# A change to a kernel

A Trainium2 kernel in raw Bass for eight cores. Each change is traced through the code before it is run; then its result is given, and at the end why.

## The inputs

From the reference program:

~~~python
kernel_name = 'mk_seq_postln_d1_jaxref_2048_572356'
def setup_inputs(seed: int = 0):
    np.random.seed(seed)
    _w = jnp.asarray
    def _L0_attn_setup():
        import jax, jax.numpy as jnp
        import numpy as np
        D_MODEL = 2048
        NHEAD = 16
        LN_EPS = 1e-05
        key = jax.random.key(seed)
        ks = jax.random.split(key, 6)
        scale = 1.0 / np.sqrt(D_MODEL)
        return {'x': jax.random.normal(ks[0], (4, 4096, D_MODEL), dtype=jnp.float32), 'Wq': jax.random.normal(ks[1], (D_MODEL, D_MODEL), dtype=jnp.float32) * scale, 'Wv': jax.random.normal(ks[2], (D_MODEL, D_MODEL), dtype=jnp.float32) * scale, 'Wg': jax.random.normal(ks[3], (D_MODEL, D_MODEL), dtype=jnp.float32) * scale, 'Wo': jax.random.normal(ks[4], (D_MODEL, D_MODEL), dtype=jnp.float32) * scale, 'beta': jnp.full((NHEAD,), -0.2, dtype=jnp.float32), 'ln_g': jnp.ones((D_MODEL,), dtype=jnp.float32), 'ln_b': jnp.zeros((D_MODEL,), dtype=jnp.float32)}
    _L0_attn_in = _L0_attn_setup()
    def _L0_ffn_setup():
        import jax, jax.numpy as jnp
        import numpy as np
        HIDDEN = 2048
        INTER = 8192
        BATCH, LOCAL_SEQ = (2, 4096)
        key = jax.random.key(seed)
        k1, k2, k3 = jax.random.split(key, 3)
        h_shard = jax.random.normal(k1, (BATCH, LOCAL_SEQ, HIDDEN), dtype=jnp.float32)
        w_gate_up = jax.random.normal(k2, (2 * INTER, HIDDEN), dtype=jnp.float32) * 0.02
        w_down = jax.random.normal(k3, (HIDDEN, INTER), dtype=jnp.float32) * 0.02
        return {'h_shard': h_shard, 'w_gate_up': w_gate_up, 'w_down': w_down}
    _L0_ffn_in = _L0_ffn_setup()
    _d = {
        "L0_attn_x": _L0_attn_in["x"],
        "L0_attn_Wq": _L0_attn_in["Wq"],
        "L0_attn_Wv": _L0_attn_in["Wv"],
        "L0_attn_Wg": _L0_attn_in["Wg"],
        "L0_attn_Wo": _L0_attn_in["Wo"],
        "L0_attn_beta": _L0_attn_in["beta"],
        "L0_attn_ln_g": _L0_attn_in["ln_g"],
        "L0_attn_ln_b": _L0_attn_in["ln_b"],
        "L0_ffn_w_gate_up": _L0_ffn_in["w_gate_up"],
        "L0_ffn_w_down": _L0_ffn_in["w_down"],
    }
    _x0 = _d["L0_attn_x"]
    _d["L0_attn_x"] = jax.random.normal(jax.random.fold_in(jax.random.key(seed), 1), (4, 2048, 2048), dtype=_x0.dtype)
    del _x0
    return _d
~~~

## The kernel

This version passes the check below. Parts that the changes do not touch are left out, as marked.

~~~python
import contextlib
import numpy as np
import concourse.bass as bass
import concourse.mybir as mybir
from concourse.bass_utils import run_bass_kernel_spmd
F32 = mybir.dt.float32
BF16 = mybir.dt.bfloat16
AF = mybir.ActivationFunctionType
ALU = mybir.AluOpType
AX = mybir.AxisListType
AP = bass.AP
D = 2048
TOK = 1024
INTER = 8192
H = 16
KT = D // 128
NCH = TOK // 128
NT = 512
NPAIR = INTER // 128
WP = 8
NW = NPAIR // WP
EPS = 1e-5
NWARM = 14
NPAN = 3 * KT - 12
RING = 8
GURING = 4
KB = 1024
BLOCKS = [(0, 2), (2, 7), (7, 16)]
SIDE0 = [[], [(2, 3), (3, 5), (5, 7)], [(7, 9), (9, 11), (11, 13), (13, 15), (15, 16)]]
PANELS = [4, 2, 1]
def sum_count(b, side, g):
    return g // 2 + 1 + 4 * side if b == 0 else 12 + 24 * (b - 1) + 8 * side + g + 1
def bank_of(g):
    return g % 6
def panel_slot(i):
    return i % RING
def panel_count(i):
    return i // RING + 1
def unit_of(u):
    return (u % 4, u // 4) if u < 8 else (u // 2, u % 2)
def pair_done(j):
    return 4 + j + 1 if j < 4 else 2 * j + 2
def last_pieces(ci):
    whole = [(n * 512, 512, n) for n in range(4)]
    return whole if ci < NCH - 1 else whole[:3] + [(1536, 256, 3), (1792, 256, 3)]
ROW_CUTS = (0, 640, 1216, D)
def build_program():
    nc = bass.Bass("TRN2", target_bir_lowering=False)
    dram = lambda n, sh: nc.dram_tensor(n, sh, F32, kind="ExternalInput").ap()
    x_t = dram("x_t", [128, KT * TOK])
    x_loc = dram("x_loc", [TOK, D])
    x_car = dram("x_car", [TOK, D])
    cflag = dram("cflag", [1, 1])
    wq0 = dram("wq0", [128, KT * 512])
    wq12 = dram("wq12", [128, 2 * KT * 512])
    wpan = dram("wpan", [NPAN * 128, KT * 128])
    wo = dram("wo", [128, KT * D])
    wgu = dram("wgu", [NPAIR * 128, 2 * KT * 128])
    wd = dram("wd", [NW * 4 * 128, WP * 512])
    beta16 = dram("beta16", [1, H])
    lng_col = dram("lng_col", [128, KT])
    lnb_col = dram("lnb_col", [128, KT])
    out_loc = nc.dram_tensor("out_loc", [TOK, D], F32, kind="ExternalOutput").ap()
    es = contextlib.ExitStack()
    sem = lambda n: es.enter_context(nc.semaphore(n))
    small = lambda n, sh, dt: es.enter_context(nc.sbuf_tensor(n, sh, dt))
    arena = small("arena", [128, 192 * KB // 4], F32)
    base = nc.sbuf_base - 192 * KB
    RA, RB, RC, RD = base, base + 32 * KB, base + 64 * KB, base + 128 * KB
    at = lambda n, sh, dt, off: nc.alloc_sbuf_tensor_at(n, sh, dt, offset=off)
    act = at("act", [128, NCH * D], BF16, RA)
    x_f = at("x_f", [128, 2 * TOK], F32, RA)
    w_f = at("w_f", [128, 2 * 512], F32, RA + 8 * KB)
    xT = at("xT", [128, KT * TOK], BF16, RB)
    gu = at("gu", [128, GURING * 2 * D], BF16, RB)
    wo_s = at("wo_s", [128, KT * D], BF16, RC)
    xcar = at("xcar", [128, NCH * D], BF16, RC + 32 * KB)
    hbuf = at("hbuf", [128, 2 * WP * TOK], BF16, RC)
    wd_s = at("wd_s", [128, 4 * WP * 512], BF16, RC + 32 * KB)
    ring = at("ring", [128, RING * KT * 128], BF16, RD)
    part = [at("part01", [128, 16 * NT], F32, RD + 32 * KB), at("part2", [128, 8 * NT], F32, RC)]
    ring2 = at("ring2", [128, KT * 512], BF16, RC + 16 * KB)
    gate = at("gate", [128, 8 * TOK], BF16, RD + 32 * KB)
    st = at("st", [128, TOK], F32, RD + 48 * KB)
    sq = at("sq", [128, TOK], F32, RD + 52 * KB)
    s1 = at("s1", [128, TOK], F32, RD + 56 * KB)
    s2 = at("s2", [128, TOK], F32, RD + 60 * KB)
    acc = at("acc", [128, NCH * D], F32, RD)
    atmp = small("atmp", [128, 2 * TOK], F32)
    abase = nc.sbuf_base - 8 * KB
    xb = at("xb", [128, 2 * D], BF16, abase)
    xsq = at("xsq", [128, 256], F32, abase)
    sil = small("sil", [128, 2 * NT], F32)
    warm = at("warm", [128, NT], BF16, nc.sbuf_base - 4 * KB)
    wr = at("wr", [128, 128], F32, nc.sbuf_base - 4 * KB)
    junk = at("junk", [128, 2 * NT], F32, nc.sbuf_base - 4 * KB)
    ones = small("ones", [128, 128], F32)
    lng = small("lng", [128, KT], F32)
    lnb = small("lnb", [128, KT], F32)
    lam = small("lam", [128, H], F32)
    ll = small("ll", [128, H], F32)
    cfl = small("cfl", [128, 1], F32)
    rcol = small("rcol", [128, NCH], F32)
    wred = small("wred", [128, NCH * H], BF16)
    x0s = small("x0s", [128, KT], BF16)
    ecol = small("ecol", [128, H * KT], BF16)
    epsc = small("epsc", [128, 1], F32)
    bns = small("bns", [128, 2 * 24], F32)
    mv = small("mv", [128, 2 * 2], F32)
    rn = small("rn", [128, 2 * 2], F32)
    fs = small("fs", [128, 2 * 16], F32)
    fm = small("fm", [128, 2 * 2], F32)
    fv = small("fv", [128, 2], F32)
    fe = small("fe", [128, 2], F32)
    fr = small("fr", [128, 2 * 2], F32)
    P = [es.enter_context(nc.psum_tensor(f"p{i}", [128, 512], F32)) for i in range(8)]
    def act_k(k, n2=None):
        if n2 is None:
            return AP(act, k * 128, [[NCH * D, 128], [D, NCH], [1, 128]])
        return AP(act, n2 * 4 * D + k * 128, [[NCH * D, 128], [D, 4], [1, 128]])
    def as_chunks(t, width, off, n):
        return AP(t, off, [[width, 128], [128, n], [1, 128]])
    d_small = sem("d_small")
    d_h = [sem(f"d_h{k}") for k in range(2)]
    d_st = [[sem(f"d_st{b}_{i}") for i in range(len(p))] for b, p in enumerate(SIDE0)]
    d_ws = [[[sem(f"d_w{b}_{e}_{i}") for i in range(4 // PANELS[b])] for e in (1, 2)] for b in range(3)]
    d_ring = [sem(f"d_ring{i}") for i in range(RING)]
    d_car, d_wo = sem("d_car"), sem("d_wo")
    d_xr = [sem(f"d_xr{i}") for i in range(NCH)]
    d_tr = [sem(f"d_tr{i}") for i in range(NCH)]
    d_gu = [sem(f"d_gu{i}") for i in range(GURING)]
    d_wd = [sem(f"d_wd{i}") for i in range(5)]
    d_out = sem("d_out")
    s_st, s_grp, s_z, s_lst, s_wo = sem("s_st"), sem("s_grp"), sem("s_z"), sem("s_lst"), sem("s_wo")
    s_gate, s_up, s_dn = sem("s_gate"), sem("s_up"), sem("s_dn")
    s_iota, s_fsc = sem("s_iota"), sem("s_fsc")
    s_castw, s_pact, s_table = sem("s_castw"), sem("s_pact"), sem("s_table")
    s_lam, s_ll, s_wexp, s_qev, s_col = sem("s_lam"), sem("s_ll"), sem("s_wexp"), sem("s_qev"), sem("s_col")
    s_sq, s_mu, s_std, s_aff, s_gsil = sem("s_sq"), sem("s_mu"), sem("s_std"), sem("s_aff"), sem("s_gsil")
    s_std2, s_xb, s_fsil = sem("s_std2"), sem("s_xb"), sem("s_fsil")
    s_fsq, s_fstd, s_on2 = sem("s_fsq"), sem("s_fstd"), sem("s_on2")
    s_warm, s_castx, s_pdve = sem("s_warm"), sem("s_cast"), sem("s_pdve")
    s_x0, s_wmul, s_wred, s_e, s_scan = sem("s_x0"), sem("s_wmul"), sem("s_wred"), sem("s_e"), sem("s_scan")
    s_y, s_s1, s_s2, s_msq, s_var = sem("s_y"), sem("s_s1"), sem("s_s2"), sem("s_msq"), sem("s_var")
    s_rstd, s_ln1, s_ar, s_a, s_y2 = sem("s_rstd"), sem("s_ln1"), sem("s_ar"), sem("s_a"), sem("s_y2")
    s_wev, s_bn, s_mv, s_rs2, s_nm2 = sem("s_wev"), sem("s_bn"), sem("s_mv"), sem("s_rs2"), sem("s_nm2")
    s_accn, s_fh, s_dacc = sem("s_accn"), sem("s_fh"), sem("s_dacc")
    s_fsum, s_fmean, s_fvar, s_fsq5 = sem("s_fsum"), sem("s_fmean"), sem("s_fvar"), sem("s_fsq5")
    s_frs, s_fnm, s_on1 = sem("s_frs"), sem("s_fnm"), sem("s_on1")
    def part_of(side, g):
        t = part[side // 2]
        return t, (8 if side == 2 else 16) * NT, (8 * (side % 2) + g) * NT
    blk = es.enter_context(nc.Block())
    @blk.sync
    def _(sy):
        for k in range(2):
            sy.dma_start(x_f[:, k * TOK:(k + 1) * TOK], x_t[:, k * TOK:(k + 1) * TOK]).then_inc(d_h[k], 16)
        sy.wait_ge(s_st, 64)
        sy.dma_start(lam[:, :], AP(beta16.tensor, 0, [[0, 128], [1, H]])).then_inc(d_small, 16)
        sy.dma_start(cfl[:, :], AP(cflag.tensor, 0, [[0, 128], [1, 1]])).then_inc(d_small, 16)
        sy.dma_start(lng[:, :], lng_col).then_inc(d_small, 16)
        sy.dma_start(lnb[:, :], lnb_col).then_inc(d_small, 16)
        for ci in (2, 3, 0, 1, 4, 5, 6, 7):
            if ci < 4:
                sy.wait_ge(s_grp, {2: 60, 3: 64, 0: 68, 1: 72}[ci])
            elif ci == 4:
                sy.wait_ge(s_y2, 12)
            elif ci == 5:
                sy.wait_ge(s_y2, 16)
            sy.dma_start(acc[:, ci * D:(ci + 1) * D],
                         x_loc[ci * 128:(ci + 1) * 128, :]).then_inc(d_xr[ci], 16)
        for c in range(NCH):
            sy.wait_ge(s_wo, 4 * (c + 1))
            sy.wait_ge(s_xb, c + 1)
            sy.dma_start_transpose(AP(act, c * D, [[NCH * D, 128], [128, KT], [1, 128]]),
                                   xb[:, (c % 2) * D:(c % 2 + 1) * D]).then_inc(d_tr[c], 16)
        for ci in range(NCH):
            for e in range(2):
                sy.wait_ge(s_on1, 2 * ci + e + 1)
                sy.dma_start(out_loc[ci * 128:(ci + 1) * 128, ROW_CUTS[e]:ROW_CUTS[e + 1]],
                             acc[:, ci * D + ROW_CUTS[e]:ci * D + ROW_CUTS[e + 1]]).then_inc(d_out, 16)
        sy.wait_ge(d_out, 16 * 3 * NCH)
    @blk.gpsimd
    def _(g):
        def startup(b, i):
            k0, k1 = SIDE0[b][i]
            g.dma_start(xT[:, k0 * TOK:k1 * TOK], x_t[:, k0 * TOK:k1 * TOK]).then_inc(d_st[b][i], 16)
            g.dma_start(ring[:, k0 * 512:k1 * 512], wq0[:, k0 * 512:k1 * 512]).then_inc(d_st[b][i], 16)
        def other_side(b, side, i):
            k0, k1 = BLOCKS[b]
            n = PANELS[b] * (k1 - k0) * 128
            o = k0 * 512 + i * n
            dst = ring[:, KT * 512 + o:KT * 512 + o + n] if side == 1 else ring2[:, o:o + n]
            src = wq12[:, (side - 1) * KT * 512 + o:(side - 1) * KT * 512 + o + n]
            g.dma_start(dst, src).then_inc(d_ws[b][side - 1][i], 16)
        def panel(i):
            s = panel_slot(i)
            if i >= 8:
                g.wait_ge(s_grp, 2 * (i - 8) + 2)
            else:
                g.wait_ge(s_st, 56 if i < 4 else 64)
            g.dma_start(ring[:, s * D:(s + 1) * D],
                        wpan[i * 128:(i + 1) * 128, :]).then_inc(d_ring[s], 16)
        def carry(c):
            g.dma_start(xcar[:, c * D:(c + 1) * D],
                        x_car[c * 128:(c + 1) * 128, :]).then_inc(d_car, 16)
        for b in range(3):
            for i in range(len(SIDE0[b])):
                startup(b, i)
            for side in (1, 2):
                for i in range(4 // PANELS[b]):
                    other_side(b, side, i)
            if b == 0:
                g.iota(rcol[:, :], [[-128, NCH]], base=TOK - 1, channel_multiplier=-1,
                       allow_small_or_imprecise_dtypes=True)
                g.memset(epsc[:, :], EPS).then_inc(s_iota, 1)
        g.memset(fs[:, :], 0.0).then_inc(s_fsc, 1)
        g.wait_ge(s_fsc, 1)
        for m in range(2):
            g.memset(fs[:, m * 16 + 15:m * 16 + 16], EPS * D * D).then_inc(s_fsc, 1)
        g.memset(ones[:, :], 1.0).then_inc(s_iota, 1)
        for i in range(4):
            panel(i)
        for c in range(4):
            carry(c)
        panel(4)
        for c in range(4, NCH):
            carry(c)
        for i in range(5, NPAN):
            panel(i)
            if i % 2 == 1:
                k = (i - 5) // 2
                if k == 0:
                    g.wait_ge(s_pdve, sum_count(2, 2, 7))
                if k == 8:
                    g.wait_ge(s_z, 2)
                g.dma_start(wo_s[:, k * D:(k + 1) * D], wo[:, k * D:(k + 1) * D]).then_inc(d_wo, 16)
        g.wait_ge(s_grp, 72)
        for j in range(NPAIR):
            if j >= GURING:
# ... lines 241 to 243 left out
            if j >= WP and j % 2 == 0:
                si = (j - WP) // 2
                if si == 0:
                    g.wait_ge(s_wo, 32)
                if si >= 4:
                    g.wait_ge(s_dn, 8 * (si - 4) + 8)
                g.dma_start(wd_s[:, (si % 4) * WP * 512:(si % 4 + 1) * WP * 512],
                            wd[si * 128:(si + 1) * 128, :]).then_inc(d_wd[si % 4], 16)
        for n in (0, 1, 3, 2):
# ... lines 253 to 257 left out
            else:
                g.wait_ge(s_up, pair_done(60))
                g.dma_start(gu[:, 0:WP * 512],
                            wd[si * 128:(si + 1) * 128, :]).then_inc(d_wd[4], 16)
    @blk.tensor
    def _(t):
        t.wait_ge(s_warm, 1)
        for _ in range(NWARM):
            t.matmul(P[7][:, :], warm[:, 0:128], warm[:, :], start=True, stop=True)
        def startup_mm(b, side, g, k):
            p, n2 = g // 2, g % 2
            k0, k1 = BLOCKS[b]
            if side == 0:
                w = ring[:, k * 512 + p * 128:k * 512 + (p + 1) * 128]
            else:
                o = k0 * 512 + (p * (k1 - k0) + k - k0) * 128
                w = ring[:, KT * 512 + o:KT * 512 + o + 128] if side == 1 else ring2[:, o:o + 128]
            return t.matmul(P[g][:, :], w, xT[:, k * TOK + n2 * NT:k * TOK + (n2 + 1) * NT],
                            start=(k == k0), stop=(k == k1 - 1))
        def startup_bank(b, side, g):
            if side == 0 and b == 0:
                return
            b0, side0 = (b, side - 1) if side else (b - 1, 2)
            if b0 == 0 and g % 2:
                t.wait_ge(s_pact, g // 2 + 1 + 4 * side0)
            else:
                t.wait_ge(s_pdve, sum_count(b0, side0, g))
        for b in range(3):
            for k in range(*BLOCKS[b]):
# ... lines 287 to 292 left out
                for g in ([0, 2, 4, 6, 1, 3, 5, 7] if k == 0 else range(8)):
# ... lines 294 to 298 left out
                    if k == BLOCKS[b][1] - 1:
                        mm.then_inc(s_st, 1)
            for side in (1, 2):
                for g in range(8):
# ... lines 303 to 305 left out
                    for k in range(*BLOCKS[b]):
                        mm = startup_mm(b, side, g, k)
                    mm.then_inc(s_st, 1)
        def panel_mm(i, g, n2, k):
            s = panel_slot(i)
            return t.matmul(P[bank_of(g)][:, :],
                            ring[:, s * D + k * 128:s * D + (k + 1) * 128],
                            xT[:, k * TOK + n2 * NT:k * TOK + (n2 + 1) * NT],
                            start=(k == 0), stop=(k == KT - 1))
        def panel_group(i, g, n2):
            for k in range(KT):
                mm = panel_mm(i, g, n2, k)
            mm.then_inc(s_grp, 1)
        def bank_free(g):
            old = g - 6
            if old < 0:
                t.wait_ge(s_pdve, sum_count(2, 2, g))
            elif old < 8:
                t.wait_ge(s_qev, old + 1)
            elif old < 40:
                t.wait_ge(s_scan, 2 * ((old - 8) // 2) + (2 if old % 2 == 0 else 1))
            else:
                t.wait_ge(s_gsil, old - 40 + 1)
        for i in range(4):
            t.wait_ge(d_ring[panel_slot(i)], 16 * panel_count(i))
            for n2 in range(2):
# ... lines 332 to 337 left out
                t.wait_ge(s_wred, 1)
                t.wait_ge(s_pdve, sum_count(2, 2, 6))
                for k in range(KT):
                    mm = panel_mm(i, g, n2, k)
                    dt = 8 * n2 + k // 2
                    if k == KT - 1:
                        mm.then_inc(s_grp, 1)
                    for c in range(4 * (k % 2), 4 * (k % 2) + 4):
                        z = t.matmul(P[6][:, dt * H:(dt + 1) * H],
                                     xcar[:, c * D + dt * 128:c * D + (dt + 1) * 128],
                                     wred[:, c * H:(c + 1) * H],
                                     start=(c == 0), stop=(c == NCH - 1))
                z.then_inc(s_z, 1)
        for h in range(H):
            i = 4 + h
            t.wait_ge(d_ring[panel_slot(i)], 16 * panel_count(i))
            for e in range(2):
                g = 8 + 2 * h + e
                bank_free(g)
                if e == 1:
                    t.wait_ge(s_col, h + 1)
                panel_group(i, g, 1 - e)
        for dt in range(KT):
            i = 20 + dt
            t.wait_ge(d_ring[panel_slot(i)], 16 * panel_count(i))
            for e in range(2):
                g = 40 + 2 * dt + e
                bank_free(g)
                if dt == 0 and e == 1:
                    t.wait_ge(s_col, H + 1)
                panel_group(i, g, 1 - e)
            if dt in (1, 2):
                f = dt - 1
                if f == 0:
                    t.wait_ge(s_iota, 2)
                    t.wait_ge(s_pdve, sum_count(2, 2, 7))
                    t.wait_ge(s_e, H)
                    t.wait_ge(s_s1, H)
                    t.wait_ge(s_s2, H - 1)
                else:
                    t.wait_ge(s_mu, 1)
                    t.wait_ge(s_var, 1)
                t.matmul(P[6][:, :], ones[:, :], s1[:, f * NT:(f + 1) * NT], start=True, stop=True)
                t.matmul(P[7][:, :], ones[:, :], s2[:, f * NT:(f + 1) * NT],
                         start=True, stop=True).then_inc(s_lst, 1)
        def wo_mm(ci, n, k):
            return t.matmul(P[(4 * ci + n) % 8][:, :],
                            act[:, ci * D + k * 128:ci * D + (k + 1) * 128],
                            wo_s[:, k * D + n * 512:k * D + (n + 1) * 512],
                            start=(k == 0), stop=(k == KT - 1))
        t.wait_ge(d_wo, 16 * KT)
        for n in range(4):
            t.wait_ge(s_gsil, [27, 28, 29, 30][n])
            for k in range(KT - 1):
                t.wait_ge(s_y2, k + 1)
                wo_mm(0, n, k)
        t.wait_ge(s_y2, KT)
        for n in range(4):
            wo_mm(0, n, KT - 1).then_inc(s_wo, 1)
        for ci in range(1, NCH):
            for n in range(4):
                idx = 4 * ci + n
                if idx >= 8:
                    t.wait_ge(s_wev, idx - 7)
                elif idx == 6:
                    t.wait_ge(s_mu, 2)
                    t.wait_ge(s_var, 2)
                for k in range(KT):
                    mm = wo_mm(ci, n, k)
                mm.then_inc(s_wo, 1)
        def unit(u):
            j, n2 = unit_of(u)
            off = (j % GURING) * 2 * D
            gb, ub = P[u % 2], P[2 + u % 2]
            t.wait_ge(d_gu[j % GURING], 16 * (j // GURING + 1))
            if u == 0 or u == 4:
                for c in range(u, u + 4):
                    t.wait_ge(d_tr[c], 16)
            if u < 2:
                t.wait_ge(s_wev, 25 + u)
            else:
                t.wait_ge(s_fsil, u - 1)
            for k in range(KT):
                mm = t.matmul(gb[:, :], gu[:, off + k * 128:off + (k + 1) * 128],
                              AP(act, n2 * 4 * D + k * 128, [[NCH * D, 128], [D, 4], [1, 128]]),
                              start=(k == 0), stop=(k == KT - 1))
            mm.then_inc(s_gate, 1)
# ... lines 425 to 428 left out
            for k in range(KT):
                mm = t.matmul(ub[:, :], gu[:, off + D + k * 128:off + D + (k + 1) * 128],
                              AP(act, n2 * 4 * D + k * 128, [[NCH * D, 128], [D, 4], [1, 128]]),
                              start=(k == 0), stop=(k == KT - 1))
            mm.then_inc(s_up, 1)
        def down_mm(w, q, ci, kk, rhs):
            hoff = (w % 2) * WP * TOK + kk * TOK + ci * 128
            return t.matmul(P[4 + q % 4][:, :], hbuf[:, hoff:hoff + 128], rhs,
                            start=(kk == 0), stop=(kk == WP - 1))
# ... lines 438 to 461 left out
        def last_rhs(n, kk, c0, cw):
            if n == 3:
                return gu[:, kk * 512 + c0 % 512:kk * 512 + c0 % 512 + cw]
            return wd_s[:, n * WP * 512 + kk * 512:n * WP * 512 + (kk + 1) * 512]
# ... lines 466 to 479 left out
    def _(sc):
        for k in range(2):
            sc.dma_start(w_f[:, k * 512:(k + 1) * 512], wq0[:, k * 512:(k + 1) * 512]).then_inc(d_h[k], 16)
        sc.wait_ge(s_warm, 1)
        sc.activation(junk[:, 512:513], warm[:, 0:1], AF.Copy).then_inc(s_table, 1)
        for k in range(2):
            sc.wait_ge(d_h[k], 32)
            sc.activation(ring[:, k * 512:(k + 1) * 512], w_f[:, k * 512:(k + 1) * 512],
                          AF.Copy).then_inc(s_castw, 1)
        for side in range(3):
            for g in range(1, 8, 2):
                sc.wait_ge(s_st, 8 * side + g + 1)
                pt, _, off = part_of(side, g)
                sc.activation(pt[:, off:off + NT], P[g][:, :], AF.Copy).then_inc(s_pact, 1)
        sc.wait_ge(d_small, 64)
        sc.activation(lam[:, :], lam[:, :], AF.Sigmoid).then_inc(s_lam, 1)
        sc.wait_ge(s_lam, 1)
        sc.activation(ll[:, :], lam[:, :], AF.Ln).then_inc(s_ll, 1)
        for g in range(8):
            if g == 2:
                sc.wait_ge(s_wmul, 1)
                sc.activation(wr[:, :], wr[:, :], AF.Exp).then_inc(s_wexp, 1)
            dt, n2 = 12 + g // 2, g % 2
            sc.wait_ge(s_grp, g + 1)
            sc.activation(act_k(dt, n2), as_chunks(P[bank_of(g)], 512, 0, 4), AF.Copy).then_inc(s_qev, 1)
        def column(h):
            if h == 0:
                sc.wait_ge(s_grp, 7)
            else:
                sc.wait_ge(s_grp, 8 + 2 * h)
            if h < H:
                sc.wait_ge(s_e, h + 1)
            col = AP(xT, 0, [[KT * TOK, 128], [TOK, KT]])
            src = ecol[:, h * KT:(h + 1) * KT] if h < H else x0s[:, :]
            sc.activation(col, src, AF.Copy).then_inc(s_col, 1)
        def square(h):
            sc.wait_ge(s_y, h + 1)
            if h >= 2:
                sc.wait_ge(s_s2, h - 1)
            dst = s2 if h == 0 else sq
            sc.activation(as_chunks(dst, TOK, 0, NCH), act_k(h), AF.Square).then_inc(s_sq, 1)
        for h in range(H):
            column(h)
            if h >= 2:
                square(h - 2)
        square(H - 2)
        column(H)
        square(H - 1)
        def silu(dt):
            for e in range(2):
                gi, n2 = 2 * dt + e, 1 - e
                if dt >= 8:
                    sc.wait_ge(s_y2, dt - 7)
                sc.wait_ge(s_grp, 40 + gi + 1)
                off = (dt % 8) * TOK + n2 * NT
                sc.activation(gate[:, off:off + NT], P[bank_of(40 + gi)][:, :],
                              AF.Silu).then_inc(s_gsil, 1)
        def mean_and_std(f):
            sl = slice(f * NT, (f + 1) * NT)
            sc.wait_ge(s_lst, f + 1)
            sc.activation(s1[:, sl], P[6][:, :], AF.Copy, scale=1.0 / D).then_inc(s_mu, 1)
            sc.wait_ge(s_var, f + 1)
            sc.activation(s2[:, sl], s2[:, sl], AF.Sqrt, bias=epsc[:, 0:1]).then_inc(s_std, 1)
        def affine(k):
            sc.wait_ge(s_a, k + 1)
            if k >= 2:
                sc.wait_ge(s_y2, k - 1)
            dst = st if k % 2 == 0 else sq
            sc.activation(dst[:, :], atmp[:, (k % 2) * TOK:(k % 2 + 1) * TOK], AF.Identity,
                          scale=lng[:, k:k + 1], bias=lnb[:, k:k + 1]).then_inc(s_aff, 1)
        sc.wait_ge(s_iota, 1)
        silu(0)
        silu(1)
        mean_and_std(0)
        silu(2)
        mean_and_std(1)
        silu(3)
        for dt in range(4, KT):
            for k in ([2 * dt - 8, 2 * dt - 7] if dt < 8 else [dt]):
                affine(k)
            silu(dt)
        def ln2(c):
            m = (c % 2) * 2
            sc.wait_ge(s_mv, c + 1)
            sc.activation(rn[:, m:m + 1], mv[:, m + 1:m + 2], AF.Sqrt,
                          bias=epsc[:, 0:1]).then_inc(s_std2, 1)
            sc.wait_ge(s_nm2, c + 1)
            if c >= 2:
                sc.wait_ge(d_tr[c - 2], 16)
            sc.activation(xb[:, (c % 2) * D:(c % 2 + 1) * D], acc[:, c * D:(c + 1) * D], AF.Identity,
                          scale=rn[:, m:m + 1], bias=rn[:, m + 1:m + 2]).then_inc(s_xb, 1)
        def ffn_silu(u):
            sc.wait_ge(s_gate, u + 1)
            if u >= 2:
                sc.wait_ge(s_fh, u - 1)
            sc.activation(sil[:, (u % 2) * NT:(u % 2 + 1) * NT], P[u % 2][:, :],
                          AF.Silu).then_inc(s_fsil, 1)
        for c in range(NCH):
# ... lines 578 to 581 left out
        for ci in range(NCH):
            m = ci % 2
            for n, (c0, cw, _) in enumerate(last_pieces(ci)[:4]):
# ... lines 585 to 588 left out
                if 4 * ci + n >= 2:
                    sc.wait_ge(s_fsq, 4 * ci + n - 1)
                sc.activation(junk[:, (n % 2) * NT:(n % 2) * NT + cw],
                              acc[:, ci * D + c0:ci * D + c0 + cw], AF.Square, scale=float(D) ** 0.5,
                              accum_out=fs[:, m * 16 + 8 + n:m * 16 + 9 + n]).then_inc(s_fsq, 1)
            sc.wait_ge(s_fvar, ci + 1)
            sc.activation(fr[:, 2 * m:2 * m + 1], fv[:, m:m + 1], AF.Sqrt,
                          scale=-1.0 / (D * D)).then_inc(s_fstd, 1)
            sc.wait_ge(s_fnm, ci + 1)
            sl = slice(ci * D + ROW_CUTS[2], (ci + 1) * D)
            sc.activation(acc[:, sl], acc[:, sl], AF.Identity, scale=fr[:, 2 * m:2 * m + 1],
                          bias=fr[:, 2 * m + 1:2 * m + 2]).then_inc(s_on2, 1)
            sc.wait_ge(s_on2, ci + 1)
            sc.dma_start(out_loc[ci * 128:(ci + 1) * 128, ROW_CUTS[2]:D], acc[:, sl]).then_inc(d_out, 16)
    @blk.vector
    def _(v):
        v.memset(warm[:, :], 0.0).then_inc(s_warm, 1)
        for k in range(2):
            v.wait_ge(d_h[k], 32)
            for n2 in range(2):
                o = k * TOK + n2 * NT
                v.tensor_copy(xT[:, o:o + NT], x_f[:, o:o + NT]).then_inc(s_castx, 1)
        for side in range(3):
            for g in range(0, 8, 2):
                v.wait_ge(s_st, 8 * side + g + 1)
                pt, _, off = part_of(side, g)
                v.tensor_copy(pt[:, off:off + NT], P[g][:, :]).then_inc(s_pdve, 1)
        for b in range(1, 3):
            for side in range(3):
                for g in range(8):
                    pt, width, off = part_of(side, g)
                    v.wait_ge(s_st, 24 * b + 8 * side + g + 1)
                    if b == 1:
                        if g % 2:
                            v.wait_ge(s_pact, 4 * side + g // 2 + 1)
                        else:
                            v.wait_ge(s_pdve, sum_count(0, side, g))
                        v.tensor_add(pt[:, off:off + NT], P[g][:, :],
                                     pt[:, off:off + NT]).then_inc(s_pdve, 1)
                    else:
                        v.wait_ge(s_pdve, sum_count(1, side, g))
                        v.tensor_add(act_k(4 * side + g // 2, g % 2), as_chunks(P[g], NT, 0, 4),
                                     as_chunks(pt, width, off, 4)).then_inc(s_pdve, 1)
        v.wait_ge(s_ll, 1)
        v.wait_ge(s_iota, 1)
        for c in range(NCH):
            op = v.tensor_scalar_mul(wr[:, c * H:(c + 1) * H], ll[:, :], rcol[:, c:c + 1])
# ... lines 636 to 641 left out
        v.wait_ge(s_castx, 4)
        v.tensor_copy(x0s[:, :], AP(xT, 0, [[KT * TOK, 128], [TOK, KT]])).then_inc(s_x0, 1)
        v.wait_ge(s_x0, 1)
        v.wait_ge(s_z, 2)
        for h in range(H):
            v.scalar_tensor_tensor(ecol[:, h * KT:(h + 1) * KT],
                                   AP(P[6], h, [[512, 128], [H, KT]]), lam[:, h:h + 1],
                                   x0s[:, :], ALU.mult, ALU.add).then_inc(s_e, 1)
        v.wait_ge(s_qev, 8)
        v.wait_ge(s_pdve, sum_count(2, 2, 7))
        for h in range(H):
            decay = AP(lam, h, [[H, 128], [0, NT]])
            v.wait_ge(s_grp, 8 + 2 * h + 2)
            if h:
                v.wait_ge(s_y, h)
            v.tensor_tensor_scan(st[:, 0:NT], decay, P[bank_of(8 + 2 * h + 1)][:, :], 0.0,
                                 ALU.mult, ALU.add).then_inc(s_scan, 1)
            v.wait_ge(s_scan, 2 * h + 1)
            v.tensor_tensor_scan(st[:, NT:TOK], decay, P[bank_of(8 + 2 * h)][:, :],
                                 st[:, NT - 1:NT], ALU.mult, ALU.add).then_inc(s_scan, 1)
            v.wait_ge(s_scan, 2 * h + 2)
            v.tensor_mul(act_k(h), act_k(h), as_chunks(st, TOK, 0, NCH)).then_inc(s_y, 1)
            v.wait_ge(s_y, h + 1)
            if h == 0:
                v.tensor_copy(as_chunks(s1, TOK, 0, NCH), act_k(h)).then_inc(s_s1, 1)
            else:
                v.wait_ge(s_s1, h)
                v.tensor_add(as_chunks(s1, TOK, 0, NCH), as_chunks(s1, TOK, 0, NCH),
                             act_k(h)).then_inc(s_s1, 1)
            if h >= 2:
                v.wait_ge(s_sq, h)
                if h >= 3:
                    v.wait_ge(s_s2, h - 2)
                v.tensor_add(s2[:, :], s2[:, :], sq[:, :]).then_inc(s_s2, 1)
        v.wait_ge(s_sq, H)
        v.wait_ge(s_s2, H - 2)
        v.tensor_add(s2[:, :], s2[:, :], sq[:, :]).then_inc(s_s2, 1)
        for f in range(2):
            sl = slice(f * NT, (f + 1) * NT)
            v.wait_ge(s_mu, f + 1)
            v.tensor_mul(st[:, sl], s1[:, sl], s1[:, sl]).then_inc(s_msq, 1)
            v.wait_ge(s_msq, f + 1)
            v.scalar_tensor_tensor(s2[:, sl], P[7][:, :], 1.0 / D, st[:, sl],
                                   ALU.mult, ALU.subtract).then_inc(s_var, 1)
            v.wait_ge(s_std, f + 1)
            v.reciprocal(s2[:, sl], s2[:, sl]).then_inc(s_rstd, 1)
            v.wait_ge(s_rstd, f + 1)
            v.scalar_tensor_tensor(s1[:, sl], s1[:, sl], -1.0, s2[:, sl],
                                   ALU.mult, ALU.mult).then_inc(s_ln1, 1)
        v.wait_ge(s_ln1, 2)
        def normalise(k):
            if k >= 2:
                v.wait_ge(s_aff, k - 1)
            a = as_chunks(atmp, 2 * TOK, (k % 2) * TOK, NCH)
            v.tensor_mul(a, act_k(k), as_chunks(s2, TOK, 0, NCH)).then_inc(s_ar, 1)
            v.wait_ge(s_ar, k + 1)
            v.tensor_add(a, a, as_chunks(s1, TOK, 0, NCH)).then_inc(s_a, 1)
        normalise(0)
        for k in range(KT):
            if k + 1 < KT:
                normalise(k + 1)
            v.wait_ge(s_aff, k + 1)
            v.wait_ge(s_gsil, 2 * k + 2)
            src = st if k % 2 == 0 else sq
            v.tensor_mul(act_k(k), as_chunks(src, TOK, 0, NCH),
                         as_chunks(gate, 8 * TOK, (k % 8) * TOK, NCH)).then_inc(s_y2, 1)
        for ci in range(NCH):
            m = ci % 2
            v.wait_ge(d_xr[ci], 16)
            for n in range(4):
                idx = 4 * ci + n
                sl = acc[:, ci * D + n * 512:ci * D + (n + 1) * 512]
                v.wait_ge(s_wo, idx + 1)
                v.tensor_add(sl, P[idx % 8][:, :], sl).then_inc(s_wev, 1)
                v.wait_ge(s_wev, idx + 1)
                v.bn_stats(bns[:, m * 24 + n * 6:m * 24 + n * 6 + 6], sl).then_inc(s_bn, 1)
            v.wait_ge(s_bn, 4 * ci + 4)
            if ci >= 2:
                v.wait_ge(s_std2, ci - 1)
            v.bn_aggr(mv[:, 2 * m:2 * m + 2], bns[:, m * 24:m * 24 + 24]).then_inc(s_mv, 1)
            v.wait_ge(s_std2, ci + 1)
            v.reciprocal(rn[:, 2 * m:2 * m + 1], rn[:, 2 * m:2 * m + 1]).then_inc(s_rs2, 1)
            v.wait_ge(s_rs2, ci + 1)
            v.scalar_tensor_tensor(rn[:, 2 * m + 1:2 * m + 2], mv[:, 2 * m:2 * m + 1], -1.0,
                                   rn[:, 2 * m:2 * m + 1], ALU.mult, ALU.mult).then_inc(s_nm2, 1)
            v.wait_ge(s_xb, ci + 1)
            v.wait_ge(s_nm2, ci + 1)
            v.tensor_scalar(acc[:, ci * D:(ci + 1) * D], acc[:, ci * D:(ci + 1) * D],
                            rn[:, 2 * m:2 * m + 1], rn[:, 2 * m + 1:2 * m + 2],
                            ALU.mult, ALU.add).then_inc(s_accn, 1)
        def down_sum(q, old, ci, n):
            sl = acc[:, ci * D + n * 512:ci * D + (n + 1) * 512]
            v.wait_ge(s_dn, q + 1)
            if q < 32:
                v.wait_ge(s_accn, NCH)
            else:
                v.wait_ge(s_dacc, old + 1)
            v.tensor_add(sl, sl, P[4 + q % 4][:, :]).then_inc(s_dacc, 1)
        for w in range(NW):
            for jj in range(WP):
                for e in range(2):
# ... lines 743 to 746 left out
                    if u == 0:
                        v.wait_ge(s_wo, 32)
                    v.wait_ge(s_up, u + 1)
                    v.wait_ge(s_fsil, u + 1)
# ... lines 751 to 759 left out
        for ci in range(NCH):
# ... lines 761 to 777 left out
            v.tensor_reduce(fm[:, 2 * m:2 * m + 2], AP(fs, m * 16, [[32, 128], [8, 2], [1, 8]]),
                            AX.X, ALU.add).then_inc(s_fsum, 1)
            v.wait_ge(s_fsum, ci + 1)
            v.scalar_tensor_tensor(fv[:, m:m + 1], fm[:, 2 * m:2 * m + 1], fm[:, 2 * m:2 * m + 1],
                                   fm[:, 2 * m + 1:2 * m + 2], ALU.mult, ALU.subtract).then_inc(s_fvar, 1)
            v.tensor_scalar_mul(fe[:, m:m + 1], fm[:, 2 * m:2 * m + 1], 1.0 / D).then_inc(s_fmean, 1)
            v.wait_ge(s_fstd, ci + 1)
            v.reciprocal(fr[:, 2 * m:2 * m + 1], fr[:, 2 * m:2 * m + 1]).then_inc(s_frs, 1)
            v.wait_ge(s_frs, ci + 1)
            v.wait_ge(s_fmean, ci + 1)
            v.scalar_tensor_tensor(fr[:, 2 * m + 1:2 * m + 2], fe[:, m:m + 1], -1.0,
                                   fr[:, 2 * m:2 * m + 1], ALU.mult, ALU.mult).then_inc(s_fnm, 1)
            for e in range(2):
                sl = acc[:, ci * D + ROW_CUTS[e]:ci * D + ROW_CUTS[e + 1]]
                v.tensor_scalar(sl, sl, fe[:, m:m + 1], fr[:, 2 * m:2 * m + 1],
                                ALU.subtract, ALU.mult).then_inc(s_on1, 1)
    es.close()
    return nc
_NC_CACHE = {}
def _get_nc():
    if "nc" not in _NC_CACHE:
        _NC_CACHE["nc"] = build_program()
    return _NC_CACHE["nc"]
def _panels(w, width):
    K, N = w.shape
    return w.reshape(K // 128, 128, N // width, width).transpose(2, 1, 0, 3).reshape(
        (N // width) * 128, (K // 128) * width)
# ... lines 805 to 833 left out
def kernel(L0_attn_x, L0_attn_Wq, L0_attn_Wv, L0_attn_Wg, L0_attn_Wo,
           L0_attn_beta, L0_attn_ln_g, L0_attn_ln_b,
           L0_ffn_w_gate_up, L0_ffn_w_down):
    B, S, _ = L0_attn_x.shape
# ... lines 838 to 851 left out
~~~

## The check

Each version is built for the chip and then run in the instruction-level simulator with its race detector on. The run must end, and the outputs must be finite and agree with the reference within bounds. A version can fail by a data race, a semaphore race, a deadlock, NaN or inf, wrong values, a read of memory that it has not written, or a refusal by the build. The simulator fills memory that was never written with NaN and refuses most reads of bytes that still belong to an earlier tile.

## Change 1, to the kernel above

~~~diff
--- before.py
+++ after.py
@@ -60,6 +60,7 @@
     beta16 = dram("beta16", [1, H])
     lng_col = dram("lng_col", [128, KT])
     lnb_col = dram("lnb_col", [128, KT])
+    ln1_row = nc.dram_tensor("ln1_row", [2, TOK], F32).ap()
     out_loc = nc.dram_tensor("out_loc", [TOK, D], F32, kind="ExternalOutput").ap()
     es = contextlib.ExitStack()
     sem = lambda n: es.enter_context(nc.semaphore(n))
@@ -93,8 +94,15 @@
     sil = small("sil", [128, 2 * NT], F32)
     warm = at("warm", [128, NT], BF16, nc.sbuf_base - 4 * KB)
     wr = at("wr", [128, 128], F32, nc.sbuf_base - 4 * KB)
+    sbase = nc.sbuf_base - 4 * KB
+    red = at("red", [128, 64], F32, sbase)
+    gat = at("gat", [32, 4 * 64], F32, sbase + 256)
+    tot = at("tot", [32, 64], F32, sbase + 1280)
+    lnm = at("lnm", [32, 64], F32, sbase + 1536)
+    lnv = at("lnv", [32, 64], F32, sbase + 1792)
+    lns = at("lns", [32, 64], F32, sbase + 2048)
+    lnt = at("lnt", [32, 64], F32, sbase + 2304)
     junk = at("junk", [128, 2 * NT], F32, nc.sbuf_base - 4 * KB)
-    ones = small("ones", [128, 128], F32)
     lng = small("lng", [128, KT], F32)
     lnb = small("lnb", [128, KT], F32)
     lam = small("lam", [128, H], F32)
@@ -126,23 +134,26 @@
     d_ws = [[[sem(f"d_w{b}_{e}_{i}") for i in range(4 // PANELS[b])] for e in (1, 2)] for b in range(3)]
     d_ring = [sem(f"d_ring{i}") for i in range(RING)]
     d_car, d_wo = sem("d_car"), sem("d_wo")
+    d_gat, d_lnw, d_lnb = sem("d_gat"), sem("d_lnw"), sem("d_lnb")
     d_xr = [sem(f"d_xr{i}") for i in range(NCH)]
     d_tr = [sem(f"d_tr{i}") for i in range(NCH)]
     d_gu = [sem(f"d_gu{i}") for i in range(GURING)]
     d_wd = [sem(f"d_wd{i}") for i in range(5)]
     d_out = sem("d_out")
-    s_st, s_grp, s_z, s_lst, s_wo = sem("s_st"), sem("s_grp"), sem("s_z"), sem("s_lst"), sem("s_wo")
+    s_st, s_grp, s_z, s_wo = sem("s_st"), sem("s_grp"), sem("s_z"), sem("s_wo")
     s_gate, s_up, s_dn = sem("s_gate"), sem("s_up"), sem("s_dn")
     s_iota, s_fsc = sem("s_iota"), sem("s_fsc")
     s_castw, s_pact, s_table = sem("s_castw"), sem("s_pact"), sem("s_table")
     s_lam, s_ll, s_wexp, s_qev, s_col = sem("s_lam"), sem("s_ll"), sem("s_wexp"), sem("s_qev"), sem("s_col")
-    s_sq, s_mu, s_std, s_aff, s_gsil = sem("s_sq"), sem("s_mu"), sem("s_std"), sem("s_aff"), sem("s_gsil")
+    s_sq, s_std, s_aff, s_gsil = sem("s_sq"), sem("s_std"), sem("s_aff"), sem("s_gsil")
     s_std2, s_xb, s_fsil = sem("s_std2"), sem("s_xb"), sem("s_fsil")
     s_fsq, s_fstd, s_on2 = sem("s_fsq"), sem("s_fstd"), sem("s_on2")
     s_warm, s_castx, s_pdve = sem("s_warm"), sem("s_cast"), sem("s_pdve")
     s_x0, s_wmul, s_wred, s_e, s_scan = sem("s_x0"), sem("s_wmul"), sem("s_wred"), sem("s_e"), sem("s_scan")
     s_y, s_s1, s_s2, s_msq, s_var = sem("s_y"), sem("s_s1"), sem("s_s2"), sem("s_msq"), sem("s_var")
+    s_trn, s_red, s_tot, s_mean = sem("s_trn"), sem("s_red"), sem("s_tot"), sem("s_mean")
     s_rstd, s_ln1, s_ar, s_a, s_y2 = sem("s_rstd"), sem("s_ln1"), sem("s_ar"), sem("s_a"), sem("s_y2")
+    s_lnt = sem("s_lnt")
     s_wev, s_bn, s_mv, s_rs2, s_nm2 = sem("s_wev"), sem("s_bn"), sem("s_mv"), sem("s_rs2"), sem("s_nm2")
     s_accn, s_fh, s_dacc = sem("s_accn"), sem("s_fh"), sem("s_dacc")
     s_fsum, s_fmean, s_fvar, s_fsq5 = sem("s_fsum"), sem("s_fmean"), sem("s_fvar"), sem("s_fsq5")
@@ -160,6 +171,15 @@
         sy.dma_start(cfl[:, :], AP(cflag.tensor, 0, [[0, 128], [1, 1]])).then_inc(d_small, 16)
         sy.dma_start(lng[:, :], lng_col).then_inc(d_small, 16)
         sy.dma_start(lnb[:, :], lnb_col).then_inc(d_small, 16)
+        sy.wait_ge(s_red, 2)
+        for e in range(4):
+            sy.dma_start(gat[:, e * 64:(e + 1) * 64], red[32 * e:32 * e + 32, :]).then_inc(d_gat, 16)
+        sy.wait_ge(s_lnt, 1)
+        sy.dma_start(AP(ln1_row.tensor, 0, [[32, 32], [TOK, 2], [1, 32]]),
+                     AP(lnt, 0, [[64, 32], [32, 2], [1, 32]])).then_inc(d_lnw, 16)
+        sy.wait_ge(d_lnw, 16)
+        for t1, e in ((s2, 1), (s1, 0)):
+            sy.dma_start(t1[:, :], AP(ln1_row.tensor, e * TOK, [[0, 128], [1, TOK]])).then_inc(d_lnb, 16)
         for ci in (2, 3, 0, 1, 4, 5, 6, 7):
             if ci < 4:
                 sy.wait_ge(s_grp, {2: 60, 3: 64, 0: 68, 1: 72}[ci])
@@ -218,7 +238,6 @@
         g.wait_ge(s_fsc, 1)
         for m in range(2):
             g.memset(fs[:, m * 16 + 15:m * 16 + 16], EPS * D * D).then_inc(s_fsc, 1)
-        g.memset(ones[:, :], 1.0).then_inc(s_iota, 1)
         for i in range(4):
             panel(i)
         for c in range(4):
@@ -366,20 +385,6 @@
                 if dt == 0 and e == 1:
                     t.wait_ge(s_col, H + 1)
                 panel_group(i, g, 1 - e)
-            if dt in (1, 2):
-                f = dt - 1
-                if f == 0:
-                    t.wait_ge(s_iota, 2)
-                    t.wait_ge(s_pdve, sum_count(2, 2, 7))
-                    t.wait_ge(s_e, H)
-                    t.wait_ge(s_s1, H)
-                    t.wait_ge(s_s2, H - 1)
-                else:
-                    t.wait_ge(s_mu, 1)
-                    t.wait_ge(s_var, 1)
-                t.matmul(P[6][:, :], ones[:, :], s1[:, f * NT:(f + 1) * NT], start=True, stop=True)
-                t.matmul(P[7][:, :], ones[:, :], s2[:, f * NT:(f + 1) * NT],
-                         start=True, stop=True).then_inc(s_lst, 1)
         def wo_mm(ci, n, k):
             return t.matmul(P[(4 * ci + n) % 8][:, :],
                             act[:, ci * D + k * 128:ci * D + (k + 1) * 128],
@@ -400,8 +405,9 @@
                 if idx >= 8:
                     t.wait_ge(s_wev, idx - 7)
                 elif idx == 6:
-                    t.wait_ge(s_mu, 2)
-                    t.wait_ge(s_var, 2)
+                    t.wait_ge(s_e, H)
+                elif idx == 7:
+                    t.wait_ge(s_pdve, sum_count(2, 2, 7))
                 for k in range(KT):
                     mm = wo_mm(ci, n, k)
                 mm.then_inc(s_wo, 1)
@@ -534,12 +540,6 @@
                 off = (dt % 8) * TOK + n2 * NT
                 sc.activation(gate[:, off:off + NT], P[bank_of(40 + gi)][:, :],
                               AF.Silu).then_inc(s_gsil, 1)
-        def mean_and_std(f):
-            sl = slice(f * NT, (f + 1) * NT)
-            sc.wait_ge(s_lst, f + 1)
-            sc.activation(s1[:, sl], P[6][:, :], AF.Copy, scale=1.0 / D).then_inc(s_mu, 1)
-            sc.wait_ge(s_var, f + 1)
-            sc.activation(s2[:, sl], s2[:, sl], AF.Sqrt, bias=epsc[:, 0:1]).then_inc(s_std, 1)
         def affine(k):
             sc.wait_ge(s_a, k + 1)
             if k >= 2:
@@ -549,11 +549,10 @@
                           scale=lng[:, k:k + 1], bias=lnb[:, k:k + 1]).then_inc(s_aff, 1)
         sc.wait_ge(s_iota, 1)
         silu(0)
-        silu(1)
-        mean_and_std(0)
-        silu(2)
-        mean_and_std(1)
-        silu(3)
+        sc.wait_ge(s_var, 1)
+        sc.activation(lnv[:, 32:64], lnv[:, 0:32], AF.Sqrt, bias=epsc[0:32, 0:1]).then_inc(s_std, 1)
+        for dt in (1, 2, 3):
+            silu(dt)
         for dt in range(4, KT):
             for k in ([2 * dt - 8, 2 * dt - 7] if dt < 8 else [dt]):
                 affine(k)
@@ -676,19 +675,30 @@
         v.wait_ge(s_sq, H)
         v.wait_ge(s_s2, H - 2)
         v.tensor_add(s2[:, :], s2[:, :], sq[:, :]).then_inc(s_s2, 1)
-        for f in range(2):
-            sl = slice(f * NT, (f + 1) * NT)
-            v.wait_ge(s_mu, f + 1)
-            v.tensor_mul(st[:, sl], s1[:, sl], s1[:, sl]).then_inc(s_msq, 1)
-            v.wait_ge(s_msq, f + 1)
-            v.scalar_tensor_tensor(s2[:, sl], P[7][:, :], 1.0 / D, st[:, sl],
-                                   ALU.mult, ALU.subtract).then_inc(s_var, 1)
-            v.wait_ge(s_std, f + 1)
-            v.reciprocal(s2[:, sl], s2[:, sl]).then_inc(s_rstd, 1)
-            v.wait_ge(s_rstd, f + 1)
-            v.scalar_tensor_tensor(s1[:, sl], s1[:, sl], -1.0, s2[:, sl],
-                                   ALU.mult, ALU.mult).then_inc(s_ln1, 1)
-        v.wait_ge(s_ln1, 2)
+        v.wait_ge(s_s1, H)
+        v.transpose(atmp[:, 0:TOK], s1[:, :]).then_inc(s_trn, 1)
+        v.wait_ge(s_s2, H - 1)
+        v.transpose(atmp[:, TOK:2 * TOK], s2[:, :]).then_inc(s_trn, 1)
+        for e in range(2):
+            v.wait_ge(s_trn, e + 1)
+            v.tensor_reduce(red[:, e * 32:(e + 1) * 32], AP(atmp, e * TOK, [[2 * TOK, 128], [32, 32], [1, 32]]),
+                            AX.X, ALU.add).then_inc(s_red, 1)
+        v.wait_ge(d_gat, 64)
+        v.tensor_reduce(tot[:, :], AP(gat, 0, [[256, 32], [1, 64], [64, 4]]), AX.X, ALU.add).then_inc(s_tot, 1)
+        v.wait_ge(s_tot, 1)
+        v.tensor_scalar_mul(lnm[:, :], tot[:, :], 1.0 / D).then_inc(s_mean, 1)
+        v.wait_ge(s_mean, 1)
+        v.tensor_mul(tot[:, 0:32], lnm[:, 0:32], lnm[:, 0:32]).then_inc(s_msq, 1)
+        v.wait_ge(s_msq, 1)
+        v.tensor_sub(lnv[:, 0:32], lnm[:, 32:64], tot[:, 0:32]).then_inc(s_var, 1)
+        v.wait_ge(s_std, 1)
+        v.reciprocal(lns[:, 32:64], lnv[:, 32:64]).then_inc(s_rstd, 1)
+        v.wait_ge(s_rstd, 1)
+        v.scalar_tensor_tensor(lns[:, 0:32], lnm[:, 0:32], -1.0, lns[:, 32:64],
+                               ALU.mult, ALU.mult).then_inc(s_ln1, 1)
+        v.wait_ge(s_ln1, 1)
+        v.transpose(lnt[:, :], lns[:, :]).then_inc(s_lnt, 1)
+        v.wait_ge(d_lnb, 32)
         def normalise(k):
             if k >= 2:
                 v.wait_ge(s_aff, k - 1)
~~~

### Trace

1. The hunks in order.
- `ln1_row`: a new DRAM tensor [2, 1024] F32 with no `kind`.
- `red`, `gat`, `tot`, `lnm`, `lnv`, `lns`, `lnt` laid at `sbase`, over `sil`/`warm`/`wr`/`junk`; `ones` removed.
- Semaphores: `s_lst` and `s_mu` removed; `d_gat`, `d_lnw`, `d_lnb`, `s_trn`, `s_red`, `s_tot`, `s_mean`, `s_lnt` added.
- Sync: four SBUF-to-SBUF gathers, one store to `ln1_row`, two broadcast loads into `s2` and `s1`, all before the `x_loc` loads.
- GpSimd: the memset of `ones` and its `s_iota` increment removed.
- PE: the statistics matmuls into P[6] and P[7] removed; the waits before idx 6 and 7 of `wo_mm` changed.
- ScalarE: `mean_and_std` replaced by one Sqrt on `lnv`.
- VectorE: statistics by transpose, reduce, gather, reduce, transpose.

2. Space. `sil` is 2*512*4 = 4096 bytes. Offsets from `sbase`: `red` 0–256, `gat` 256–1280, `tot` 1280–1536, `lnm` –1792, `lnv` –2048, `lns` –2304, `lnt` –2560. None overlap and all fit in 4096. `ones` frees 512 bytes. `junk` still uses `nc.sbuf_base - 4 * KB` after `warm` and `wr` used the same expression, so it too lands on `sil`.

3. Who else owns those bytes? `warm` (0–1024) is read by the first PE matmuls and the ScalarE table touch; `junk[:, 512:513]` is byte 2048. PE and ScalarE increments that VectorE waits on (`s_st`, `s_sq`) come long after both. `wr` (0–512) feeds `wred`; PE waits `s_wred` 1, increments `s_z`, and VectorE waits `s_z` 2 before the ecol loop, hence before `red` is written. The later owner is `sil`: `ffn_silu(0)` waits `s_gate` 1, which follows the Wo matmuls, which need `s_y2` 16, which follows VectorE's `v.wait_ge(d_lnb, 32)`. Sync issued those loads only after `d_lnw` 16, so `lnt` has been read by then. Closed.

4. Transposes. `v.wait_ge(s_s1, H)`: `s_s1` gets one increment per h, 16. `s_s2` gets h = 2..15, 14, plus the final one, 15 = `H - 1`. Both meet their waits. The Trainium skill (VectorE page) says the DVE transpose works in independent 32×32 blocks, so atmp[32a+i, 32b+j] = s1[32a+j, 32b+i]. Is a full 128×128 transpose needed? The reduce over `[32, 32], [1, 32]` gives red[32a+i, b] = sum over j of s1[32a+j, 32b+i]: the partial sum of token 32b+i over quadrant a. Block form is exactly what is required. Columns 32–63 hold the same for `s2`. F32 is 4 bytes; the skill states no dtype limit for this transpose, which leaves a small residue.

5. Gather. Sync waits `s_red` 2, then gat[i, 64a+c] = red[32a+i, c]. All four DMAs share `d_gat`; the only wait is the full 64, so an early partial count cannot satisfy it. The reduce `[[256, 32], [1, 64], [64, 4]]` yields tot[i, c] = sum over a. Row length 256 matches `gat`'s 4*64. With 16 chunks already summed in `s1`, the total covers 2048 features.

6. Small arithmetic. `lnm` = tot/2048 (`s_tot` waited). `tot[:, 0:32]` is overwritten by mean² only after `s_mean`. `lnv[:, 0:32]` = E[x²] − mean², after `s_msq`. ScalarE waits `s_var` 1 and writes `lnv[:, 32:64]` = sqrt(var+eps); `epsc[0:32]` is ready because `sc.wait_ge(s_iota, 1)` still precedes it. VectorE waits `s_std` 1 and forms the reciprocal in `lns[:, 32:64]`, waits `s_rstd`, then −mean·rstd in `lns[:, 0:32]`, waits `s_ln1`. The same-engine read-after-write hazard named by the Trainium skill is covered by a wait at each link. Every input starts on partition 0, so two-input instructions stay in one quadrant.

7. Second transpose and the store. lnt[b, i] = shift of token 32b+i; lnt[b, 32+i] = rstd. Destination `[[32, 32], [TOK, 2], [1, 32]]` puts e=0 at 32b+i and e=1 at 1024+32b+i. First: b=0, tokens 0–31; middle: b=16, 512–543; last: b=31, 992–1023. The source `[[64, 32], [32, 2], [1, 32]]` steps partitions only in dim 0. Loads: `(s2, 1)` takes rstd, `(s1, 0)` takes the shift. `normalise` computes act·s2 + s1, so the roles match the old ones. The DRAM read follows `sy.wait_ge(d_lnw, 16)`, the completion wait the Trainium skill's DMA page requires. The repeated partition step 0 is on the source side. `d_lnb` is waited at its full 32.

8. Overwrites of `s1`/`s2` by DMA: their last readers are the two transposes; `s_red` 2 follows `s_trn` 2, and sync waited it. `atmp`: `normalise(0)` overwrites what the reduces read; VectorE's own `d_gat` wait comes after sync's `s_red` wait, so the reads are complete. Another tenant, `xb`, is written late.

9. `st` was formerly touched in the variance stage. `affine(0)` writes `st` after `s_a` 1; its last reader, the h=15 multiply, is covered by `v.wait_ge(s_y, h + 1)`. `affine(1)` writes `sq` after `s_a` 2; the last sq read is covered by `s_s2` 15.

10. PE banks. P[6] was last used for z, read by the ecol operations: idx 6 waits `s_e` 16. P[7] was last read at count 12+24+16+8 = 60: idx 7 waits `sum_count(2, 2, 7)` = 60. Were the dropped waits covering P[4] and P[5]? Their last panel groups are g=70 and 71, `s_gsil` 31 and 32; `t.wait_ge(s_y2, KT)` follows VectorE's `s_gsil` 32 wait. Safe.

11. `s_iota` now reaches 1. The printed waits on ScalarE and VectorE ask for 1; the only printed wait for 2 went with the matmuls. Lines 636–641 are left out and cannot be checked for it.

12. Deadlock? ScalarE stands at `s_var` after `silu(0)`. VectorE needs `d_gat`, which sync supplies after `s_red`. `silu(0)` needs `s_grp` 42; g=40, 41 need scans and `s_col` 17, both issued before. PE can then stall at g=48 on `s_gsil` 3, but neither VectorE's chain nor sync's needs that. Sync reaches the x_loc loads after `s_lnt`; before that nothing waits on `d_xr` except VectorE's later Wo loop. No cycle.

13. `acc` covers RD to RD+64 KB. ci = 7 lies over `s1`/`s2`; its load follows sync's `s_y2` 16 wait in the same stream. By then VectorE has waited `d_lnb` and finished every normalise. ci = 6 over `st`/`sq` is under the same wait. Closed.

14. Semaphores: roughly 130 names against the 256 on the core, of which some are reserved.

15. Weighing. No ordering fault or index fault emerged. The riskiest new access is the broadcast reload of `s1`/`s2` through DRAM, closed by `sy.wait_ge(s_red, 2)`, `sy.wait_ge(d_lnw, 16)` and `v.wait_ge(d_lnb, 32)`. What remains is builder acceptance of the F32 block transpose and of a DRAM tensor without `kind`. The forecast is that the version passes.

Verdict before the run: it passes the check (chance of passing: 87 in 100).

### Result

The version passed the check. It also gave the right result on a Trainium2 chip.

## Why change 1 passed

A near version was refused by the build:

~~~text
AssertionError: ran out of SBUF while allocating tensor rn (dt.float32[128, 4]); need 16B, have 16B (base=229328, top=229344)
  line 854, in kernel: res = run_bass_kernel_spmd(_get_nc(), in_maps, core_ids=list(range(8)))
  line 808, in _get_nc: _NC_CACHE["nc"] = build_program()
  line 117, in build_program: rn = small("rn", [128, 2 * 2], F32)
  line 67, in <lambda>: small = lambda n, sh, dt: es.enter_context(nc.sbuf_tensor(n, sh, dt))
~~~

From that version to this one:

~~~diff
--- before.py
+++ after.py
@@ -95,12 +95,13 @@
     warm = at("warm", [128, NT], BF16, nc.sbuf_base - 4 * KB)
     wr = at("wr", [128, 128], F32, nc.sbuf_base - 4 * KB)
+    sbase = nc.sbuf_base - 4 * KB
+    red = at("red", [128, 64], F32, sbase)
+    gat = at("gat", [32, 4 * 64], F32, sbase + 256)
+    tot = at("tot", [32, 64], F32, sbase + 1280)
+    lnm = at("lnm", [32, 64], F32, sbase + 1536)
+    lnv = at("lnv", [32, 64], F32, sbase + 1792)
+    lns = at("lns", [32, 64], F32, sbase + 2048)
+    lnt = at("lnt", [32, 64], F32, sbase + 2304)
     junk = at("junk", [128, 2 * NT], F32, nc.sbuf_base - 4 * KB)
-    red = small("red", [128, 64], F32)
-    gat = small("gat", [32, 4 * 64], F32)
-    tot = small("tot", [32, 64], F32)
-    lnm = small("lnm", [32, 64], F32)
-    lnv = small("lnv", [32, 2 * 32], F32)
-    lns = small("lns", [32, 64], F32)
-    lnt = small("lnt", [32, 64], F32)
     lng = small("lng", [128, KT], F32)
     lnb = small("lnb", [128, KT], F32)
~~~

The seven small statistics tiles fit only because they take no new SBUF. `sbase = nc.sbuf_base - 4 * KB` puts them in the 4096 bytes of `sil`: 256 + 1024 + 5*256 = 2560 bytes, ending at offset 2560.

The near version allocated the same seven with `small(...)`. Dropping `ones` returned 512 bytes, so it asked for 2048 net. The build stopped at `rn`: "need 16B, have 16B (base=229328, top=229344)". The deciding rule comes from the message: what is newly allocated must fit below the top, and the builder found no room for `rn`, with `fs`, `fm`, `fv`, `fe` and `fr` still to come. With the overlay, 2560 bytes fewer are allocated before `rn`, against 192 bytes for `rn` and those five before any padding.

Sharing bytes then needs ordering, which the code gives. The matmuls on `warm` finish before VectorE gets the `s_st` counts, and the table touch finishes before it gets the `s_pact` counts. `wr` is finished before `v.wait_ge(s_z, 2)`, through `t.wait_ge(s_wred, 1)`; the lines that produce `s_wred` are left out. `sil` is first written after `s_gate` 1, which lies behind `s_y2` 16. VectorE reaches that only past `v.wait_ge(d_lnb, 32)`, and sync issues those loads after `sy.wait_ge(d_lnw, 16)`, when `lnt` has been read.

The transpose through 32x32 blocks agrees with the skill page on VectorE, and the run passed.

The trace in hindsight. The forecast was right. Steps 2 and 3 decided it: 2560 bytes of tiles inside the 4096 of `sil`, with the earlier and later owners ordered. Step 2 never formed the allocation total, so it did not see how near the top the allocator stands; the near version's message supplies that. Recomputed: `sum_count(2, 2, 7)` = 60, `s_s2` = 15, `s_gsil` 31 and 32 for g = 70 and 71, and 129 semaphores against "roughly 130". Step 3's claim that `wr` feeds `wred` rests on left-out lines. The result settles step 4's doubt about the F32 transpose and step 15's about a DRAM tensor without `kind`: both built, and the kernel was right on the chip.

To carry over. When a change adds small SBUF tiles to a nearly full kernel, check whether each is newly allocated or laid over existing bytes, add up the allocated ones, and for each overlay find the waits that separate it from the owner before and the owner after.
